# A change to a kernel

A Trainium2 kernel in raw Bass. Each change is traced through the code before it is run; then its result is given, and at the end why.

## The inputs

From the reference program:

~~~python
kernel_name = 'mk_perceiver_d1_seqx_r2_7542b3'
~~~

The reference program's inputs, by name, type and shape:

~~~text
x: float32 [2, 512, 512]
ctx_1024: float32 [2, 8192, 512]
L0_xattn_w_q: float32 [512, 512]
L0_xattn_w_kv: float32 [512, 64]
L0_xattn_w_concat: float32 [512, 512]
L0_attn_w_qkv: float32 [512, 1536]
L0_attn_b_qkv: float32 [1536]
L0_attn_w_proj: float32 [512, 512]
L0_attn_b_proj: float32 [512]
L0_ffn_gate_w: float32 [512, 8]
L0_ffn_Wu: float32 [8, 512, 128]
L0_ffn_Wv: float32 [8, 512, 128]
L0_ffn_Wo: float32 [8, 128, 512]
~~~

## The kernel

This version passes the check below. Parts that the changes do not touch are left out, as marked.

~~~python
from contextlib import ExitStack
import concourse.bass as bass
from concourse import mybir
ALU = mybir.AluOpType
ACT = mybir.ActivationFunctionType
F32 = mybir.dt.float32
F32R = mybir.dt.float32r
F16 = mybir.dt.float16
BF16 = mybir.dt.bfloat16
I32 = mybir.dt.int32
AX = mybir.AxisListType.X
P = 128
N_BANK = 512
DH = 32
SHIFT_UNIT = 64.0
EPS_LN = 1e-5
EPS_Z = 1e-8
EXPONENT_BITS = 0x7F800000
GAP_LIMIT = 60.0
def perceiver_block(nc, x, ctx_in, w_q, w_kv, w_concat, w_qkv, b_qkv, w_proj, b_proj, gate_w, w_u, w_v, w_o, out):
    B, L, D = x.shape
    M = ctx_in.shape[1]
    H = D // DH
    E, _, R = w_u.shape
    DC = D // P
    LT = L // P
    TT = B * LT
    NG = B * M // N_BANK
    GB = NG // B
    KT = M // P
    UNITS = B * H
    STEPS = KT // 2
    NP = 8
    LEAD = 5
    SCALE = float(DH) ** -0.5
    CONSTS = 2 + 4 + 9 + E
    OC = 2 * DH + 1
    with ExitStack() as stack:
        def sb(name, shape, dt=F32):
            return stack.enter_context(nc.sbuf_tensor(name, shape, dt))
        def sem(name):
            return stack.enter_context(nc.semaphore(name))
        psum = stack.enter_context(nc.psum_tensor("psum", [P, 8, N_BANK], F32))
        resid = sb("resid", [P, TT, D])
        wkv_hi = sb("wkv_hi", [P, DC, 4 * DH], F32R)
        with ExitStack() as same:
            wkv_sb = same.enter_context(nc.sbuf_tensor("wkv_sb", [P, DC, 4, DH], F32))
        wkv_lo = sb("wkv_lo", [P, DC, 4 * DH], F32R)
        ident = sb("ident", [P, P])
        blockmask = sb("blockmask", [P, P + 4])
        bn6 = sb("bn6", [P, TT, 6])
# ... lines 52 to 74 left out
        with ExitStack() as same:
            arena = same.enter_context(nc.sbuf_tensor("arena", [P, 176 * 256 + 64], F32))
        def parts_of_arena(prefix, blocks, holder):
            made, at = {}, 0
            for kib, size in list(blocks.items()) + [(176.25, 0)]:
                if kib > at:
                    holder.enter_context(nc.sbuf_tensor("%s_gap%d" % (prefix, at), [P, int((kib - at) * 256)], F32))
                if size:
                    made[kib] = holder.enter_context(nc.sbuf_tensor("%s_%d" % (prefix, kib), [P, size * 256], F32R))
                at = kib + size
            return made
# ... lines 86 to 89 left out
        def region(kib, shape, dt=F32):
            n = 1
            for s in shape:
                n *= s
            size = 4 if dt == F32 else 2
            a = arena[:, int(kib * 256):int(kib * 256) + n * size // 4]
            if size == 2:
                a = a.bitcast(dt)
            names = "abcd"[:len(shape)]
            if len(shape) == 1:
                return a
            return a.rearrange("p (%s) -> p %s" % (" ".join(names), " ".join(names)), **dict(zip(names, shape)))
        featT = region(160.25, [DC, TT * P])
        def chunks(part, n):
            return part[:].rearrange("p (a n) -> p a n", a=n)
# ... lines 105 to 133 left out
        feat_hi = chunks(late_parts[160.25], DC)
        feat_lo = chunks(late_parts[56], DC)
        wu_at, wv_at, wo_at = (0, 8), (32, 40), (16, 48)
        def experts_of(part):
            return part[:].rearrange("p (e c r) -> p e c r", e=E // 2, c=DC)
        wu_sb, wv_sb = ([region(k, [E // 2, DC, R]) for k in at] for at in (wu_at, wv_at))
        wu_lo, wv_lo = ([experts_of(late_parts[k]) for k in at] for at in (wu_at, wv_at))
        wu_hi, wv_hi = ([experts_of(late_parts[k]) for k in at] for at in ((80, 88), (96, 104)))
        wo_sb = [region(k, [E // 2, D]) for k in wo_at]
        wo_lo = [chunks(late_parts[k], E // 2) for k in wo_at]
        wo_hi = [chunks(late_parts[k], E // 2) for k in (112, 120)]
# ... lines 145 to 150 left out
        ela = region(138, [2, N_BANK])
        elb = region(142, [1, N_BANK])
        la = region(144, [TT, D])
        bproj_sb = sb("bproj_sb", [P, D])
        bq_sb = sb("bq_sb", [P, DC])
        gate_sb = sb("gate_sb", [P, DC, E])
        lg = sb("lg", [P, TT, E])
        gate = sb("gate", [P, TT, E])
        gmax = sb("gmax", [P, TT])
        gsum = sb("gsum", [P, TT])
        ge = sb("ge", [P, TT, E])
        cmpa = region(24, [TT * E, E])
        cmpb = region(26, [TT * E, E])
# ... lines 164 to 166 left out
        ffe = region(137, [2, N_BANK])
        fft = region(141, [2, N_BANK])
        ffs = late_parts[128][:].rearrange("p (h s n) -> p h s n", h=2, s=2)
        ffs_hi, ffs_lo = ffs[:, 0], ffs[:, 1]
        names = """x_loaded wq_loaded wkv_loaded ctx_loaded0 ctx_loaded1 ctx_loaded2 ctx_loaded3 consts_ready
            dve_link act_link bn_done std_done xn_ready xT_tp xT_copied q_mm q_copied
            ctx_tp ctxT_copied ctxT_split wkv_split ext_ready key_hi unit_rows kv_mm kv_copied stat_done kparts_ready v_scaled q_ready qparts_loaded0 qparts_loaded1 wc_loaded v_tp v_hi v_copied
            max_scores max_read shift_cols shift_tp shift_ready shift_loaded shift_final q_hi qpos_ready qneg_ready box_mm box_hi_ready box_ready box_read box_loaded gap_ready gap_count flag_ready
            scores_ready exp_done lo_ready prob_slot_free out_slot_free heads_ready sums_done
            late_loaded concat_tp concat_copied concat_mm concat_added ffnw_loaded bias_loaded
            qkv_q qkv_qexp qkv_qdone qkv_k qkv_kb qkv_kexp qkv_kdone qkv_v qkv_vdone state_mm state_done
            la_mm la_done la_tp la_copied proj_mm proj_added
            xT_split wqkv_high wqkv_split wproj_high wproj_split ffnw_high ffnw_split la_split
            logit_mm logit_done gate_exp gate_done ffn_u ffn_v ffn_exp ffn_s ffn_s_hi ffn_s_split ffn_y ffn_added out_done""".split()
        s = {n: sem(n) for n in names}
        x_loaded, wq_loaded, wkv_loaded, consts_ready = (s[n] for n in ("x_loaded", "wq_loaded", "wkv_loaded", "consts_ready"))
        ctx_loaded = [s[f"ctx_loaded{i}"] for i in range(4)]
        x_dram = x.rearrange("b (t p) d -> p (b t) d", p=P)
        out_dram = out.rearrange("b (t p) d -> p (b t) d", p=P)
        ctx_dram = ctx_in.rearrange("b m d -> (b m) d").rearrange("(g t p) d -> g p t d", p=P, t=4)
        block = stack.enter_context(nc.Block())
        @block.sync
        def _(sp):
            def load(dst, src, signal):
                return sp.dma_start(dst, src).then_inc(signal, 16)
            load(resid[:], x_dram, x_loaded)
            for c in range(4):
# ... lines 194 to 232 left out
            sp.dma_start(bq_sb[:], b_qkv[0:D].rearrange("(c p) -> p c", p=P), allow_slow_non_contiguous=True)\
                .then_inc(s["bias_loaded"], 16)
            load(gate_sb[:], gate_w.rearrange("(c p) e -> p c e", p=P), s["bias_loaded"])
            sp.wait_ge(s["heads_ready"], TT)
# ... lines 237 to 249 left out
            for t in range(TT):
                sp.wait_ge(s["ffn_added"], (E - 1) * TT + t + 1)
                load(out_dram[:, t], resid[:, t], s["out_done"])
            sp.wait_ge(s["out_done"], 16 * TT)
        @block.gpsimd
        def _(pool):
            done = [0]
            def step(ins):
                done[0] += 1
                ins.then_inc(consts_ready, 1)
                pool.wait_ge(consts_ready, done[0])
            step(nc.gpsimd.memset(ident[:], 0.0))
            step(nc.gpsimd.affine_select(out=ident[:], in_=ident[:], compare_op=ALU.not_equal, fill=1.0, base=0,
                                         pattern=[[-1, P]], channel_multiplier=1))
            step(nc.gpsimd.memset(kparts[3 * DH:3 * DH + 2, 0:M], SHIFT_UNIT))
            step(nc.gpsimd.memset(ones[:], 1.0))
            step(nc.gpsimd.memset(zeros[:], 0.0))
            step(nc.gpsimd.memset(boxw[:], 0.0))
            step(nc.gpsimd.memset(blockmask[:], 0.0))
            for j in range(4):
                rows = slice(DH * j, DH * (j + 1))
                step(nc.gpsimd.memset(blockmask[rows, DH * j:DH * (j + 1)], 1.0))
                step(nc.gpsimd.memset(blockmask[rows, P + j:P + j + 1], 1.0))
            step(nc.gpsimd.memset(lower[:], 0.0))
            for e in range(1, E):
                step(nc.gpsimd.memset(lower[:, e, 0:e], 1.0))
            assert done[0] == CONSTS
            pool.wait_ge(s["v_tp"], KT // 16)
            nc.gpsimd.memset(kparts[3 * DH:3 * DH + 2, M:2 * M], SHIFT_UNIT).then_inc(s["unit_rows"], 1)
        @block.scalar
        def _(act):
            def layernorm_std(k):
                act.wait_ge(s["bn_done"], k + 1)
                nc.scalar.activation(std[:], mv[:, :, 1], ACT.Sqrt).then_inc(s["std_done"], 1)
# ... lines 284 to 291 left out
            def copy_context(c, group):
                for half in range(2):
                    act.wait_ge(s["ctx_tp"], group * 2 + (half + 1))
                    if half == 0:
                        act.wait_ge(s["kv_mm"], group + 1)
                    nc.scalar.copy(ctxT_hi[:, c % 2, 2 * half:2 * half + 2, :],
                                   psum[:, 2 * half:2 * half + 2, :]).then_inc(s["ctxT_copied"], 1)
            def copy_keys(c, group):
                act.wait_ge(s["kv_mm"], group + 3)
                nc.scalar.activation(kvT[:, bass.ds(group * N_BANK, N_BANK)], psum[:, 4 + c % 2, :], ACT.Copy,
                                     accum_out=kstat[:, 2, bass.ds(group, 1)]).then_inc(s["kv_copied"], 1)
            def some(start, size):
                return slice(start, start + size) if isinstance(start, int) else bass.ds(start, size)
            def scale_keys(b, start, size):
                keys = some(start, size)
                nc.scalar.activation(kparts[0:3 * DH, keys], kvT[0:3 * DH, keys], ACT.Copy,
                                     scale=kinv[0:3 * DH, b:b + 1]).then_inc(s["key_hi"], 1)
            def scale_values(i, j):
                keys = slice((4 * i + j) * N_BANK, (4 * i + j + 1) * N_BANK) if isinstance(i, int) else \
                    bass.ds(i * (4 * N_BANK) + j * N_BANK, N_BANK)
                turn = slice(i, i + 1) if isinstance(i, int) else bass.ds(i, 1)
                nc.scalar.activation(vT[0][DH * j:DH * (j + 1), turn].rearrange("p i n -> p (i n)"), kvT[3 * DH:4 * DH, keys],
                                     ACT.Copy, scale=kinv[3 * DH:4 * DH, 0:1]).then_inc(s["v_scaled"], 1)
# ... lines 315 to 338 left out
            def queries_above(b):
                if b:
                    act.wait_ge(s["box_mm"], b * DC)
                nc.scalar.activation(qpos, qT[:, b * DC:(b + 1) * DC], ACT.Relu, scale=qpow[:, b:b + 1])\
                    .then_inc(s["qpos_ready"], 1)
            def queries_high(b):
                cs = slice(b * DC, (b + 1) * DC)
                nc.scalar.activation(qhi[:, cs], qT[:, cs], ACT.Copy, scale=qpow[:, b:b + 1]).then_inc(s["q_hi"], 1)
            def values_high(i):
                act.wait_ge(s["v_tp"], i + 1)
                nc.scalar.copy(v_sb[:, 16 * i:16 * (i + 1), 0:DH].rearrange("p (j t) d -> p j t d", j=4),
                               psum[:, (i + 4) % 8, :].rearrange("p (t j d) -> p j t d", t=4, j=4)).then_inc(s["v_hi"], 1)
            def bound_high(b):
                act.wait_ge(s["box_mm"], (b + 1) * DC)
                if b:
                    act.wait_ge(s["q_ready"], 1)
                nc.scalar.copy(box_hi[b][0:4], psum[0:4, b * DC:(b + 1) * DC, :]).then_inc(s["box_hi_ready"], 1)
            act.wait_ge(s["ext_ready"], 1)
            queries_above(0)
# ... lines 358 to 373 left out
            act.wait_ge(consts_ready, CONSTS)
            nc.scalar.activation(warm[:, 0:1], ident[:, 0:1], ACT.Exp).then_inc(s["act_link"], 1)
            def exp_round(step0):
                for j in range(NP):
                    act.wait_ge(s["scores_ready"], step0 + (j + 1))
                    act.wait_ge(s["prob_slot_free"], step0 + (j + 1))
                    sl = 2 * (j % 2)
                    nc.scalar.activation(prob[:, j], psum[:, sl:sl + 2, :].rearrange("p a n -> p (a n)"),
                                         ACT.Exp, scale=SCALE).then_inc(s["exp_done"], 1)
            def copy_sums(u, slot):
                act.wait_ge(s["prob_slot_free"], u * STEPS + (STEPS + NP))
                nc.scalar.copy(sums[:, bass.ds(u, 1)].rearrange("p u t c -> p (u t c)"),
                               psum[:, 4 + slot, 0:LT * OC]).then_inc(s["out_slot_free"], 1)
            def exp_unit(u, before=None):
                exp_round(u * STEPS)
                if before is not None:
                    copy_sums(*before)
                with act.Fori(1, STEPS // NP) as i:
                    exp_round(i * NP + u * STEPS)
# ... lines 393 to 398 left out
            for i in range(TT):
                act.wait_ge(s["concat_tp"], i + 1)
                nc.scalar.activation(featT[:, :, i * P:(i + 1) * P],
                                     psum[:, i % 2, :].rearrange("p (c q) -> p c q", c=DC), ACT.Copy,
                                     scale=vpow[:, i // LT:i // LT + 1]).then_inc(s["concat_copied"], 1)
            act.wait_ge(s["late_loaded"], 64)
            for part in range(3):
                nc.scalar.copy(wqkv_hi[part], wqkv_sb[part])\
                    .then_inc(s["wqkv_high"], 1)
            nc.scalar.copy(wproj_hi, wproj_sb).then_inc(s["wproj_high"], 1)
            layernorm_std(1)
            for i in range(2 * DC):
                b, c = divmod(i, DC)
                act.wait_ge(s["xT_tp"], 2 * DC + i + 1)
                nc.scalar.copy(feat_hi[:, c, b * L:(b + 1) * L], psum[:, i, :]).then_inc(s["xT_copied"], 1)
            act.wait_ge(s["bias_loaded"], 64)
            for i in range(2 * DC):
                b, c = divmod(i, DC)
# ... lines 417 to 421 left out
            for t in range(TT):
# ... lines 423 to 425 left out
                else:
                    act.wait_ge(s["qkv_kdone"], max(t - 1, 1))
                nc.scalar.activation(ela[:, t % 2], kf[:, t], ACT.Exp).then_inc(s["qkv_kexp"], 1)
            act.wait_ge(s["ffnw_loaded"], 16 * (2 * E + 2))
            act.wait_ge(s["la_mm"], TT)
            for i in range(TT):
# ... lines 432 to 434 left out
                if i < E:
                    half, e = divmod(i, E // 2)
                    for high, loaded in ((wu_hi, wu_sb), (wv_hi, wv_sb), (wo_hi, wo_sb)):
                        nc.scalar.copy(high[half][:, e], loaded[half][:, e]).then_inc(s["ffnw_high"], 1)
            layernorm_std(2)
            for i in range(2 * DC):
                b, c = divmod(i, DC)
                act.wait_ge(s["xT_tp"], 4 * DC + i + 1)
                nc.scalar.copy(feat_hi[:, c, b * L:(b + 1) * L], psum[:, i, :]).then_inc(s["xT_copied"], 1)
            act.wait_ge(s["logit_done"], 1)
            nc.scalar.activation(ge[:], lg[:], ACT.Exp).then_inc(s["gate_exp"], 1)
            def products_high(i):
                act.wait_ge(s["ffn_s"], i + 1)
                if i >= 2:
                    act.wait_ge(s["ffn_y"], (i - 1) * LT)
                nc.scalar.copy(ffs_hi[:, i % 2], fft[:, i % 2]).then_inc(s["ffn_s_hi"], 1)
            for i in range(E * B):
                act.wait_ge(s["ffn_u"], i + 1)
                if i >= 2:
                    act.wait_ge(s["ffn_s"], i - 1)
                nc.scalar.activation(ffe[:, i % 2], psum[:, i % 2, :], ACT.Sigmoid).then_inc(s["ffn_exp"], 1)
                if i:
                    products_high(i - 1)
            products_high(E * B - 1)
        @block.vector
        def _(dve):
            n = [0]
            def link(ins):
                n[0] += 1
                ins.then_inc(s["dve_link"], 1)
                dve.wait_ge(s["dve_link"], n[0])
            def layernorm(k, dst):
                for t in range(TT):
                    last = nc.vector.bn_stats(bn6[:, t], resid[:, t])
                link(last)
                for t in range(TT):
                    last = nc.vector.bn_aggr(mv[:, t], bn6[:, t])
                link(last)
                nc.vector.tensor_scalar(mv[:, :, 1], mv[:, :, 1], EPS_LN, None, ALU.add).then_inc(s["bn_done"], 1)
                dve.wait_ge(s["std_done"], k + 1)
                link(nc.vector.reciprocal(rstd[:], std[:]))
                for t in range(TT):
                    nc.vector.tensor_scalar(dst[:, t], resid[:, t], mv[:, t, 0:1], rstd[:, t:t + 1],
                                            ALU.subtract, ALU.mult).then_inc(s["xn_ready"], 1)
            dve.wait_ge(x_loaded, 16)
            layernorm(0, xnorm)
            dve.wait_ge(wkv_loaded, 64)
            wkv_flat = wkv_sb[:].rearrange("p c a n -> p c (a n)")
            link(nc.vector.tensor_copy(wkv_hi[:], wkv_flat))
            nc.vector.tensor_tensor(wkv_lo[:], wkv_flat, wkv_hi[:].bitcast(F32), ALU.subtract).then_inc(s["wkv_split"], 1)
            def split_context(c, group):
                for half in range(2):
                    dve.wait_ge(s["ctxT_copied"], group * 2 + (half + 1))
                    fs = slice(2 * half, 2 * half + 2)
                    nc.vector.tensor_tensor(ctxT_lo[:, c % 2, fs, :], psum[:, fs, :], ctxT_hi[:, c % 2, fs, :].bitcast(F32),
                                            ALU.subtract).then_inc(s["ctxT_split"], 1)
            def extremes(group):
                dve.wait_ge(s["kv_copied"], group + 1)
                src = kvT[:, bass.ds(group * N_BANK, N_BANK)]
                nc.vector.tensor_reduce(kstat[:, 0, bass.ds(group, 1)], src, AX, ALU.max)
                nc.vector.tensor_reduce(kstat[:, 1, bass.ds(group, 1)], src, AX, ALU.min).then_inc(s["stat_done"], 1)
            def key_low(b, start, size, count):
                dve.wait_ge(s["key_hi"], count)
                keys = slice(start, start + size) if isinstance(start, int) else bass.ds(start, size)
                return nc.vector.scalar_tensor_tensor(kparts[DH:2 * DH, keys], kvT[DH:2 * DH, keys],
                                                      kinv[DH:2 * DH, b:b + 1], kparts[DH:2 * DH, keys],
                                                      ALU.mult, ALU.subtract)
# ... lines 502 to 534 left out
            def queries_below(b):
                if b:
                    dve.wait_ge(s["box_mm"], b * DC)
                nc.vector.tensor_scalar(qneg, qT[:, b * DC:(b + 1) * DC], qpow[:, b:b + 1], 0.0, ALU.mult, ALU.min)\
                    .then_inc(s["qneg_ready"], 1)
# ... lines 540 to 565 left out
            def queries_low(b):
                cs = slice(b * DC, (b + 1) * DC)
                dve.wait_ge(s["q_hi"], b + 1)
                nc.vector.scalar_tensor_tensor(qlo[:, cs], qT[:, cs], qpow[:, b:b + 1], qhi[:, cs],
                                               ALU.mult, ALU.subtract).then_inc(s["q_ready"], 1)
            def value_low(i):
                dve.wait_ge(s["v_hi"], i + 1)
                tiles = slice(16 * i, 16 * (i + 1))
                v_of = v_sb[:, tiles].rearrange("p (j t) c -> p j t c", j=4)
                nc.vector.tensor_tensor(v_of[:, :, :, DH:2 * DH], psum[:, (i + 4) % 8, :].rearrange("p (t j d) -> p j t d", t=4, j=4),
                                        v_of[:, :, :, 0:DH], ALU.subtract).then_inc(s["v_copied"], 1)
            def bound(b):
                dve.wait_ge(s["box_hi_ready"], b + 1)
                nc.vector.tensor_tensor(box_lo[b][0:4], psum[0:4, b * DC:(b + 1) * DC, :], box_hi[b][0:4], ALU.subtract)\
                    .then_inc(s["box_ready"], 1)
                nc.vector.tensor_reduce(gap[DH:DH + 4, b:b + 1], psum[DH:DH + 4, b * DC:(b + 1) * DC, :].rearrange("p a n -> p (a n)"),
                                        AX, ALU.max).then_inc(s["box_read"], 1)
# ... lines 583 to 602 left out
            with dve.If(dve.value_load(go_general[0:1, 0:1], min_val=0, max_val=1) > 0):
# ... lines 604 to 620 left out
                nc.vector.scalar_tensor_tensor(shift_lo[:], psum[:, 0, 0:P], -1.0 / SHIFT_UNIT, shift_hi[:],
                                               ALU.mult, ALU.subtract).then_inc(s["shift_ready"], 1)
            with dve.Fori(0, UNITS * STEPS // NP) as i:
                for j in range(0, NP, 2):
# ... lines 625 to 638 left out
                                            sum_rec[:, us, t:t + 1].broadcast_to([P, H, DH]), ALU.mult)\
                        .then_inc(s["heads_ready"], 1)
            for t in range(TT):
                dve.wait_ge(s["concat_mm"], t + 1)
                nc.vector.tensor_tensor(resid[:, t], psum[:, 2 + t % 2, :], resid[:, t], ALU.add)\
                    .then_inc(s["concat_added"], 1)
            dve.wait_ge(s["concat_added"], TT)
            layernorm(1, xn2)
            def low_part(dst, src, high):
                return nc.vector.tensor_tensor(dst, src, high.bitcast(F32), ALU.subtract)
            def split_tokens(k):
                for i in range(2 * DC):
                    b, c = divmod(i, DC)
                    cols = slice(b * L, (b + 1) * L)
                    dve.wait_ge(s["xT_copied"], 2 * DC * k + i + 1)
                    low_part(feat_lo[:, c, cols], psum[:, i, :], feat_hi[:, c, cols]).then_inc(s["xT_split"], 1)
            def split_wqkv(part):
                dve.wait_ge(s["wqkv_high"], part + 1)
                low_part(wqkv_lo[part], wqkv_sb[part], wqkv_hi[part]).then_inc(s["wqkv_split"], 1)
            split_wqkv(0)
            split_tokens(1)
            split_wqkv(1)
            split_wqkv(2)
            dve.wait_ge(s["wproj_high"], 1)
            low_part(wproj_lo, wproj_sb, wproj_hi).then_inc(s["wproj_split"], 1)
            dve.wait_ge(s["bias_loaded"], 64)
            for i in range(2 * DC):
                b, c = divmod(i, DC)
                dve.wait_ge(s["qkv_qexp"], i + 1)
                link(nc.vector.tensor_scalar(elb[:, 0], psum[:, i % 2, :], bq_sb[:, c:c + 1], 0.0, ALU.add, ALU.max))
                nc.vector.scalar_tensor_tensor(qf[:, c, b * L:(b + 1) * L], ela[:, i % 2], 1.0, elb[:, 0],
                                               ALU.min, ALU.add).then_inc(s["qkv_qdone"], 1)
                dve.wait_ge(s["qkv_qdone"], i + 1)
            link(nc.vector.memset(vf[:, :, :, P:P + 1], 1.0))
            for t in range(TT):
                dve.wait_ge(s["qkv_k"], t + 1)
                nc.vector.tensor_tensor(kf[:, t], psum[:, 2 + t % 2, :], bias_kv[:, 0:D], ALU.add).then_inc(s["qkv_kb"], 1)
                dve.wait_ge(s["qkv_v"], t + 1)
                nc.vector.tensor_tensor(vf[:, t, :, 0:P], psum[:, 4 + t % 2, :].rearrange("p (c n) -> p c n", c=DC),
# ... lines 678 to 696 left out
                    last = nc.vector.tensor_tensor(
                        la[:, t, a * 256:(a + 1) * 256].rearrange("p (c j d) -> p c j d", c=2, j=4),
                        o[:, a, :, 0:P].rearrange("p c (j d) -> p c j d", j=4),
                        zden[:, a].rearrange("p c (j o) -> p c j o", o=1).broadcast_to([P, 2, 4, DH]), ALU.mult)
                last.then_inc(s["la_done"], 1)
                dve.wait_ge(s["la_done"], t + 1)
            for t in range(TT):
                nc.vector.tensor_tensor(resid[:, t], resid[:, t], bproj_sb[:], ALU.add).then_inc(s["dve_link"], 1)
                n[0] += 1
            dve.wait_ge(s["dve_link"], n[0])
            def add_projection(t):
                dve.wait_ge(s["proj_mm"], t + 1)
                nc.vector.tensor_tensor(resid[:, t], psum[:, 6 + t % 2, :], resid[:, t], ALU.add)\
                    .then_inc(s["proj_added"], 1)
            for t in range(TT):
                cols = slice(t * P, (t + 1) * P)
                dve.wait_ge(s["la_copied"], t + 1)
                low_part(feat_lo[:, :, cols], psum[:, 4 + t % 2, :].rearrange("p (c q) -> p c q", c=DC), feat_hi[:, :, cols])\
                    .then_inc(s["la_split"], 1)
                if t:
                    add_projection(t - 1)
                if t < E:
                    dve.wait_ge(s["ffnw_high"], 3 * (t + 1))
                    half, e = divmod(t, E // 2)
                    for low, loaded, high in ((wu_lo, wu_sb, wu_hi), (wv_lo, wv_sb, wv_hi), (wo_lo, wo_sb, wo_hi)):
                        last = low_part(low[half][:, e], loaded[half][:, e], high[half][:, e])
                    last.then_inc(s["ffnw_split"], 1)
            add_projection(TT - 1)
            dve.wait_ge(s["proj_added"], TT)
            layernorm(2, xn2)
            split_tokens(2)
            dve.wait_ge(consts_ready, CONSTS)
            dve.wait_ge(s["logit_mm"], 1)
            link(nc.vector.tensor_copy(lg[:], psum[:, 7, 0:TT * E].rearrange("p (t e) -> p t e", e=E)))
            flat = lg[:].rearrange("p t e -> p (t e)")
            for e in range(E):
                le = lg[:, :, e:e + 1].broadcast_to([P, TT, E])
                ca = cmpa.rearrange("p (t e) j -> p t e j", e=E)[:, :, e, :]
                cb = cmpb.rearrange("p (t e) j -> p t e j", e=E)[:, :, e, :]
                nc.vector.tensor_tensor(ca, lg[:], le, ALU.is_gt)
# ... lines 737 to 742 left out
            nc.vector.tensor_tensor(lg[:], lg[:], gmax[:].rearrange("p (t o) -> p t o", o=1).broadcast_to([P, TT, E]),
                                    ALU.subtract).then_inc(s["logit_done"], 1)
            dve.wait_ge(s["gate_exp"], 1)
            link(nc.vector.tensor_tensor(gate[:], ge[:], rank[:], ALU.mult))
            link(nc.vector.tensor_reduce(gsum[:], gate[:], AX, ALU.add))
            link(nc.vector.reciprocal(gsum[:], gsum[:]))
            link(nc.vector.tensor_tensor(gate[:], gate[:],
                                         gsum[:].rearrange("p (t o) -> p t o", o=1).broadcast_to([P, TT, E]), ALU.mult))
            def add_experts(i):
                e, b = divmod(i, B)
                for t in range(LT):
                    k = i * LT + t
                    dve.wait_ge(s["ffn_y"], k + 1)
                    tok = b * LT + t
                    if e:
                        dve.wait_ge(s["ffn_added"], k - B * LT + 1)
                    nc.vector.scalar_tensor_tensor(resid[:, tok], psum[:, 4 + k % 4, :], gate[:, tok, e:e + 1],
                                                   resid[:, tok], ALU.mult, ALU.add).then_inc(s["ffn_added"], 1)
            for i in range(E * B):
                dve.wait_ge(s["ffn_exp"], i + 1)
                if i >= 2:
                    dve.wait_ge(s["ffn_s_hi"], i - 1)
                link(nc.vector.tensor_tensor(fft[:, i % 2], psum[:, i % 2, :], ffe[:, i % 2], ALU.mult))
                dve.wait_ge(s["ffn_v"], i + 1)
                nc.vector.tensor_tensor(fft[:, i % 2], psum[:, 2 + i % 2, :], fft[:, i % 2], ALU.mult)\
                    .then_inc(s["ffn_s"], 1)
                dve.wait_ge(s["ffn_s_hi"], i + 1)
                low_part(ffs_lo[:, i % 2], fft[:, i % 2], ffs_hi[:, i % 2]).then_inc(s["ffn_s_split"], 1)
                if i >= 1:
                    add_experts(i - 1)
            add_experts(E * B - 1)
        @block.tensor
        def _(pe):
            def transpose_tokens(k, src):
                for i in range(2 * DC):
                    b, c = divmod(i, DC)
                    if c == 0:
                        pe.wait_ge(s["xn_ready"], k * TT + (b + 1) * LT)
                    for t in range(LT):
                        last = nc.tensor.transpose(psum[:, i, t * P:(t + 1) * P],
                                                   src[:, b * LT + t, c * P:(c + 1) * P], ident[:])
                    last.then_inc(s["xT_tp"], 1)
# ... lines 785 to 796 left out
            pe.sem_inc(s["kv_mm"], 2)
            def transpose_context(c, loaded, copied):
                pe.wait_ge(ctx_loaded[c], loaded)
                for half in range(2):
                    if copied is not None:
                        pe.wait_ge(s["ctxT_split"], copied + half)
                    for cc in range(2):
                        for t in range(4):
                            f = 2 * half + cc
                            last = nc.tensor.transpose(psum[:, f, t * P:(t + 1) * P],
                                                       ctx_ring[:, c, t, f * P:(f + 1) * P], ident[:])
                    last.then_inc(s["ctx_tp"], 1)
            def multiply_context(c, copied, free):
                pe.wait_ge(s["ctxT_split"], copied)
                if free is not None:
                    pe.wait_ge(s["kv_copied"], free)
                products = [(w, t, f) for f in range(DC) for w, t in ((wkv_hi, ctxT_hi), (wkv_hi, ctxT_lo), (wkv_lo, ctxT_hi))]
                for n, (w, t, f) in enumerate(products):
                    last = nc.tensor.matmul(psum[:, 4 + c % 2, :], w[:, f], t[:, c % 2, f, :],
                                            start=(n == 0), stop=(n == len(products) - 1))
                last.then_inc(s["kv_mm"], 1)
# ... lines 818 to 836 left out
            def transpose_values(banks):
                for i in banks:
                    b, turn = divmod(i, KT // 16)
                    for t in range(4):
                        last = nc.tensor.transpose(psum[:, (i + 4) % 8, t * P:(t + 1) * P], vT[b][:, turn, t * P:(t + 1) * P],
                                                   ident[:])
                    last.then_inc(s["v_tp"], 1)
            def bound(b):
                pe.wait_ge(s["qneg_ready"], b + 1)
                pe.wait_ge(s["qpos_ready"], b + 1)
                for c in range(DC):
                    nc.tensor.matmul(psum[0:DH + 4, b * DC + c, :], boxw[:, b, 0], qpos[:, c], start=True, stop=False)
                    nc.tensor.matmul(psum[0:DH + 4, b * DC + c, :], boxw[:, b, 1], qneg[:, c], start=False, stop=True)\
                        .then_inc(s["box_mm"], 1)
# ... lines 851 to 888 left out
            def scores(b, h, step, j, count):
                pe.wait_ge(s["exp_done"], count)
                q = qparts[0:3 * DH + 2, bass.ds(h + b * H, 1), :].rearrange("p u q -> p (u q)")
                for a in range(2):
                    keys = kparts[0:3 * DH + 2, bass.ds(step * (2 * P) + (b * M + a * P), P)]
                    last = nc.tensor.matmul(psum[:, 2 * (j % 2) + a, :], keys, q, start=True, stop=True)
                last.then_inc(s["scores_ready"], 1)
            def values(b, step, j, pairs_done, slot, last_step):
                if j % 2 == 0:
                    pe.wait_ge(s["lo_ready"], pairs_done)
                hi = prob[:, j].bitcast(BF16).rearrange("p (n two) -> p n two", two=2)[:, :, 1]
                for a in range(2):
                    v = v_sb[:, bass.ds(step * 2 + (b * KT + a), 1), :].rearrange("p k c -> p (k c)")
                    for t in range(LT):
                        q = slice(a * N_BANK + t * P, a * N_BANK + (t + 1) * P)
                        for part, lhs in enumerate((hi[:, q], prob_lo[:, j, q])):
                            mm = nc.tensor.matmul(psum[:, 4 + slot, t * OC:(t + 1) * OC], lhs, v, start=False,
                                                  stop=(last_step and a == 1 and part == 1), skip_group_check=True)
                mm.then_inc(s["prob_slot_free"], 1)
# ... lines 908 to 912 left out
                def round_of_steps(i, last_round):
                    for j in range(NP):
                        step = i * NP + j
                        count = u * STEPS + step
                        if not (last_round and j >= NP - LEAD):
                            scores(b, h, step + LEAD, j + LEAD, count + (LEAD + 1))
                        elif nxt is not None:
                            scores(nxt[0], nxt[1], j - (NP - LEAD), j + LEAD, count + (LEAD + 1))
                        values(b, step, j, u * (STEPS // 2) + i * (NP // 2) + (j // 2 + 1), slot, last_round and j == NP - 1)
# ... lines 922 to 934 left out
            def token_products(src_rows, dst, weights, cols, signal):
                for c in range(DC):
                    last = nc.tensor.matmul(dst, featT[:, c, src_rows], weights[:, c, cols],
                                            start=(c == 0), stop=(c == DC - 1))
                last.then_inc(signal, 1)
            def split_products(dst, left, right, signal):
                pairs = [(left[0](c), right[0](c)) for c in range(DC)] + [(left[0](c), right[1](c)) for c in range(DC)] + \
                    [(left[1](c), right[0](c)) for c in range(DC)]
                for n, (l, r) in enumerate(pairs):
                    last = nc.tensor.matmul(dst, l, r, start=(n == 0), stop=(n == len(pairs) - 1))
                last.then_inc(signal, 1)
            def parts(high, low, cols):
                return lambda c: high[:, c, cols], lambda c: low[:, c, cols]
            def concat(t):
                pe.wait_ge(s["concat_copied"], t + 1)
                if t >= 2:
                    pe.wait_ge(s["concat_added"], t - 1)
                token_products(slice(t * P, (t + 1) * P), psum[:, 2 + t % 2, :], wc_sb, slice(0, D), s["concat_mm"])
            for t in range(TT):
# ... lines 954 to 984 left out
            for i in range(2 * DC):
                b, c = divmod(i, DC)
                pe.wait_ge(s["qkv_kdone"], (b + 1) * LT)
                pe.wait_ge(s["qkv_vdone"], (b + 1) * LT)
                if i >= 2:
                    pe.wait_ge(s["state_done"], i - 1)
# ... lines 991 to 1004 left out
            def project(t):
                pe.wait_ge(s["la_split"], t + 1)
                if t >= 2:
                    pe.wait_ge(s["proj_added"], t - 1)
                split_products(psum[:, 6 + t % 2, :], parts(feat_hi, feat_lo, slice(t * P, (t + 1) * P)),
                               parts(wproj_hi, wproj_lo, slice(0, D)), s["proj_mm"])
# ... lines 1011 to 1016 left out
                last.then_inc(s["la_tp"], 1)
                if t:
                    project(t - 1)
            project(TT - 1)
            transpose_tokens(2, xn2)
            pe.wait_ge(s["xT_split"], 4 * DC)
            for t in range(TT):
                pairs = [(f, c) for c in range(DC) for f in (feat_hi.bitcast(F32), feat_lo.bitcast(F32))]
                for n, (f, c) in enumerate(pairs):
                    last = nc.tensor.matmul(psum[:, 7, t * E:(t + 1) * E], f[:, c, t * P:(t + 1) * P],
                                            gate_sb[:, c, :], start=(n == 0), stop=(n == len(pairs) - 1))
            last.then_inc(s["logit_mm"], 1)
            pe.wait_ge(s["ffnw_split"], E)
            pe.wait_ge(s["logit_done"], 1)
            def expert_out(i):
                e, b = divmod(i, B)
                pe.wait_ge(s["ffn_s_split"], i + 1)
                half, k_half = divmod(e, E // 2)
                high, low = wo_hi[half][:, k_half, :], wo_lo[half][:, k_half, :]
                for t in range(LT):
                    k = i * LT + t
                    if k >= 4:
                        pe.wait_ge(s["ffn_added"], k - 3)
                    rows = slice(t * P, (t + 1) * P)
                    dst = psum[:, 4 + k % 4, :]
                    nc.tensor.matmul(dst, ffs_hi[:, i % 2, rows], high, start=True, stop=False)
                    nc.tensor.matmul(dst, ffs_hi[:, i % 2, rows], low, start=False, stop=False)
                    nc.tensor.matmul(dst, ffs_lo[:, i % 2, rows], high, start=False, stop=True).then_inc(s["ffn_y"], 1)
            for i in range(E * B):
                e, b = divmod(i, B)
                if i >= 2:
                    pe.wait_ge(s["ffn_s"], i - 1)
                half, k_half = divmod(e, E // 2)
                for bank, high, low, signal in ((0, wu_hi, wu_lo, s["ffn_u"]), (2, wv_hi, wv_lo, s["ffn_v"])):
                    split_products(psum[:, bank + i % 2, :], parts(high[half][:, k_half], low[half][:, k_half], slice(0, R)),
                                   parts(feat_hi, feat_lo, slice(b * L, (b + 1) * L)), signal)
                if i:
                    expert_out(i - 1)
            expert_out(E * B - 1)
_INS = ['x', 'ctx_1024', 'L0_xattn_w_q', 'L0_xattn_w_kv', 'L0_xattn_w_concat', 'L0_attn_w_qkv', 'L0_attn_b_qkv',
        'L0_attn_w_proj', 'L0_attn_b_proj', 'L0_ffn_gate_w', 'L0_ffn_Wu', 'L0_ffn_Wv', 'L0_ffn_Wo']
_OUTS = [((2, 512, 512), 'float32')]
def kernel(**inputs):
    import numpy as _np
    import concourse.bacc as _bacc
# ... lines 1062 to 1065 left out
    for name in _INS:
        a = _np.ascontiguousarray(inputs[name])
        arrays[f"in_{name}_dram"] = a
        args.append(nc.dram_tensor(f"in_{name}_dram", a.shape, _mybir.dt.from_np(a.dtype), kind="ExternalInput").ap())
    for i, (shape, dtype) in enumerate(_OUTS):
        dt = _mybir.dt.from_np(_np.dtype(dtype))
        args.append(nc.dram_tensor(f"out_{i}_dram", shape, dt, kind="ExternalOutput").ap())
# ... lines 1073 to 1077 left out
~~~

## The check

Each version is built for the chip and then run in the instruction-level simulator with its race detector on. The run must end, and the outputs must be finite and agree with the reference within bounds. A version can fail by a data race, a semaphore race, a deadlock, NaN or inf, wrong values, a read of memory that it has not written, or a refusal by the build. The simulator fills memory that was never written with NaN and refuses most reads of bytes that still belong to an earlier tile.

## Change 1, to the kernel above

~~~diff
--- before.py
+++ after.py
@@ -154,6 +154,9 @@
         bproj_sb = sb("bproj_sb", [P, D])
         bq_sb = sb("bq_sb", [P, DC])
         gate_sb = sb("gate_sb", [P, DC, E])
+        gate_hi = sb("gate_hi", [P, DC, E], F32R)
+        gate_lo = sb("gate_lo", [P, DC, E], F32R)
+        lg_rows = region(145, [B, N_BANK])
         lg = sb("lg", [P, TT, E])
         gate = sb("gate", [P, TT, E])
         gmax = sb("gmax", [P, TT])
@@ -177,7 +180,7 @@
             qkv_q qkv_qexp qkv_qdone qkv_k qkv_kb qkv_kexp qkv_kdone qkv_v qkv_vdone state_mm state_done
             la_mm la_done la_tp la_copied proj_mm proj_added
             xT_split wqkv_high wqkv_split wproj_high wproj_split ffnw_high ffnw_split la_split
-            logit_mm logit_done gate_exp gate_done ffn_u ffn_v ffn_exp ffn_s ffn_s_hi ffn_s_split ffn_y ffn_added out_done""".split()
+            gate_high gate_split logit_rows logit_rows_copied logit_tp logit_read logit_done gate_exp gate_done ffn_u ffn_v ffn_sigmoid ffn_s ffn_s_hi ffn_s_split ffn_y ffn_added out_done""".split()
         s = {n: sem(n) for n in names}
         x_loaded, wq_loaded, wkv_loaded, consts_ready = (s[n] for n in ("x_loaded", "wq_loaded", "wkv_loaded", "consts_ready"))
         ctx_loaded = [s[f"ctx_loaded{i}"] for i in range(4)]
@@ -406,6 +409,8 @@
                 nc.scalar.copy(wqkv_hi[part], wqkv_sb[part])\
                     .then_inc(s["wqkv_high"], 1)
             nc.scalar.copy(wproj_hi, wproj_sb).then_inc(s["wproj_high"], 1)
+            act.wait_ge(s["bias_loaded"], 64)
+            nc.scalar.copy(gate_hi[:], gate_sb[:]).then_inc(s["gate_high"], 1)
             layernorm_std(1)
             for i in range(2 * DC):
                 b, c = divmod(i, DC)
@@ -441,19 +446,26 @@
                 b, c = divmod(i, DC)
                 act.wait_ge(s["xT_tp"], 4 * DC + i + 1)
                 nc.scalar.copy(feat_hi[:, c, b * L:(b + 1) * L], psum[:, i, :]).then_inc(s["xT_copied"], 1)
-            act.wait_ge(s["logit_done"], 1)
-            nc.scalar.activation(ge[:], lg[:], ACT.Exp).then_inc(s["gate_exp"], 1)
+            for b in range(B):
+                act.wait_ge(s["logit_rows"], b + 1)
+                nc.scalar.copy(lg_rows[0:E, b], psum[0:E, 6 + b, :]).then_inc(s["logit_rows_copied"], 1)
             def products_high(i):
                 act.wait_ge(s["ffn_s"], i + 1)
                 if i >= 2:
                     act.wait_ge(s["ffn_y"], (i - 1) * LT)
                 nc.scalar.copy(ffs_hi[:, i % 2], fft[:, i % 2]).then_inc(s["ffn_s_hi"], 1)
-            for i in range(E * B):
+            def sigmoid(i):
                 act.wait_ge(s["ffn_u"], i + 1)
                 if i >= 2:
                     act.wait_ge(s["ffn_s"], i - 1)
-                nc.scalar.activation(ffe[:, i % 2], psum[:, i % 2, :], ACT.Sigmoid).then_inc(s["ffn_exp"], 1)
-                if i:
+                nc.scalar.activation(ffe[:, i % 2], psum[:, i % 2, :], ACT.Sigmoid).then_inc(s["ffn_sigmoid"], 1)
+            sigmoid(0)
+            products_high(0)
+            act.wait_ge(s["logit_done"], 1)
+            nc.scalar.activation(ge[:], lg[:], ACT.Exp).then_inc(s["gate_exp"], 1)
+            for i in range(1, E * B):
+                sigmoid(i)
+                if i >= 2:
                     products_high(i - 1)
             products_high(E * B - 1)
         @block.vector
@@ -463,10 +475,10 @@
                 n[0] += 1
                 ins.then_inc(s["dve_link"], 1)
                 dve.wait_ge(s["dve_link"], n[0])
+            def statistics(t):
+                return nc.vector.bn_stats(bn6[:, t], resid[:, t])
             def layernorm(k, dst):
-                for t in range(TT):
-                    last = nc.vector.bn_stats(bn6[:, t], resid[:, t])
-                link(last)
+                link(statistics(TT - 1))
                 for t in range(TT):
                     last = nc.vector.bn_aggr(mv[:, t], bn6[:, t])
                 link(last)
@@ -477,6 +489,8 @@
                     nc.vector.tensor_scalar(dst[:, t], resid[:, t], mv[:, t, 0:1], rstd[:, t:t + 1],
                                             ALU.subtract, ALU.mult).then_inc(s["xn_ready"], 1)
             dve.wait_ge(x_loaded, 16)
+            for t in range(TT - 1):
+                statistics(t)
             layernorm(0, xnorm)
             dve.wait_ge(wkv_loaded, 64)
             wkv_flat = wkv_sb[:].rearrange("p c a n -> p c (a n)")
@@ -642,7 +656,9 @@
                 dve.wait_ge(s["concat_mm"], t + 1)
                 nc.vector.tensor_tensor(resid[:, t], psum[:, 2 + t % 2, :], resid[:, t], ALU.add)\
                     .then_inc(s["concat_added"], 1)
-            dve.wait_ge(s["concat_added"], TT)
+                dve.wait_ge(s["concat_added"], t + 1)
+                if t < TT - 1:
+                    statistics(t)
             layernorm(1, xn2)
             def low_part(dst, src, high):
                 return nc.vector.tensor_tensor(dst, src, high.bitcast(F32), ALU.subtract)
@@ -659,6 +675,10 @@
             split_tokens(1)
             split_wqkv(1)
             split_wqkv(2)
+            dve.wait_ge(s["gate_high"], 1)
+            low_part(gate_lo[:], gate_sb[:], gate_hi[:]).then_inc(s["gate_split"], 1)
+            for t in range(TT):
+                link(nc.vector.tensor_tensor(resid[:, t], resid[:, t], bproj_sb[:], ALU.add))
             dve.wait_ge(s["wproj_high"], 1)
             low_part(wproj_lo, wproj_sb, wproj_hi).then_inc(s["wproj_split"], 1)
             dve.wait_ge(s["bias_loaded"], 64)
@@ -700,14 +720,16 @@
                         zden[:, a].rearrange("p c (j o) -> p c j o", o=1).broadcast_to([P, 2, 4, DH]), ALU.mult)
                 last.then_inc(s["la_done"], 1)
                 dve.wait_ge(s["la_done"], t + 1)
-            for t in range(TT):
-                nc.vector.tensor_tensor(resid[:, t], resid[:, t], bproj_sb[:], ALU.add).then_inc(s["dve_link"], 1)
-                n[0] += 1
-            dve.wait_ge(s["dve_link"], n[0])
             def add_projection(t):
                 dve.wait_ge(s["proj_mm"], t + 1)
                 nc.vector.tensor_tensor(resid[:, t], psum[:, 6 + t % 2, :], resid[:, t], ALU.add)\
                     .then_inc(s["proj_added"], 1)
+            def split_expert(k):
+                dve.wait_ge(s["ffnw_high"], 3 * (k + 1))
+                half, e = divmod(k, E // 2)
+                for low, loaded, high in ((wu_lo, wu_sb, wu_hi), (wv_lo, wv_sb, wv_hi), (wo_lo, wo_sb, wo_hi)):
+                    last = low_part(low[half][:, e], loaded[half][:, e], high[half][:, e])
+                last.then_inc(s["ffnw_split"], 1)
             for t in range(TT):
                 cols = slice(t * P, (t + 1) * P)
                 dve.wait_ge(s["la_copied"], t + 1)
@@ -715,19 +737,39 @@
                     .then_inc(s["la_split"], 1)
                 if t:
                     add_projection(t - 1)
-                if t < E:
-                    dve.wait_ge(s["ffnw_high"], 3 * (t + 1))
-                    half, e = divmod(t, E // 2)
-                    for low, loaded, high in ((wu_lo, wu_sb, wu_hi), (wv_lo, wv_sb, wv_hi), (wo_lo, wo_sb, wo_hi)):
-                        last = low_part(low[half][:, e], loaded[half][:, e], high[half][:, e])
-                    last.then_inc(s["ffnw_split"], 1)
+                    dve.wait_ge(s["proj_added"], t)
+                    statistics(t - 1)
+                if 1 <= t <= 2:
+                    split_expert(t - 1)
             add_projection(TT - 1)
             dve.wait_ge(s["proj_added"], TT)
             layernorm(2, xn2)
             split_tokens(2)
+            def add_experts(i):
+                e, b = divmod(i, B)
+                for t in range(LT):
+                    k = i * LT + t
+                    dve.wait_ge(s["ffn_y"], k + 1)
+                    tok = b * LT + t
+                    if e:
+                        dve.wait_ge(s["ffn_added"], k - B * LT + 1)
+                    nc.vector.scalar_tensor_tensor(resid[:, tok], psum[:, 4 + k % 4, :], gate[:, tok, e:e + 1],
+                                                   resid[:, tok], ALU.mult, ALU.add).then_inc(s["ffn_added"], 1)
+            def expert_products(i):
+                dve.wait_ge(s["ffn_sigmoid"], i + 1)
+                if i >= 2:
+                    dve.wait_ge(s["ffn_s_hi"], i - 1)
+                link(nc.vector.tensor_tensor(fft[:, i % 2], psum[:, i % 2, :], ffe[:, i % 2], ALU.mult))
+                dve.wait_ge(s["ffn_v"], i + 1)
+                nc.vector.tensor_tensor(fft[:, i % 2], psum[:, 2 + i % 2, :], fft[:, i % 2], ALU.mult)\
+                    .then_inc(s["ffn_s"], 1)
+                dve.wait_ge(s["ffn_s_hi"], i + 1)
+                low_part(ffs_lo[:, i % 2], fft[:, i % 2], ffs_hi[:, i % 2]).then_inc(s["ffn_s_split"], 1)
+            expert_products(0)
             dve.wait_ge(consts_ready, CONSTS)
-            dve.wait_ge(s["logit_mm"], 1)
-            link(nc.vector.tensor_copy(lg[:], psum[:, 7, 0:TT * E].rearrange("p (t e) -> p t e", e=E)))
+            dve.wait_ge(s["logit_tp"], 1)
+            nc.vector.tensor_copy(lg[:], psum[:, 7, 0:TT * E].rearrange("p (t e) -> p t e", e=E)).then_inc(s["logit_read"], 1)
+            dve.wait_ge(s["logit_read"], 1)
             flat = lg[:].rearrange("p t e -> p (t e)")
             for e in range(E):
                 le = lg[:, :, e:e + 1].broadcast_to([P, TT, E])
@@ -748,28 +790,11 @@
             link(nc.vector.reciprocal(gsum[:], gsum[:]))
             link(nc.vector.tensor_tensor(gate[:], gate[:],
                                          gsum[:].rearrange("p (t o) -> p t o", o=1).broadcast_to([P, TT, E]), ALU.mult))
-            def add_experts(i):
-                e, b = divmod(i, B)
-                for t in range(LT):
-                    k = i * LT + t
-                    dve.wait_ge(s["ffn_y"], k + 1)
-                    tok = b * LT + t
-                    if e:
-                        dve.wait_ge(s["ffn_added"], k - B * LT + 1)
-                    nc.vector.scalar_tensor_tensor(resid[:, tok], psum[:, 4 + k % 4, :], gate[:, tok, e:e + 1],
-                                                   resid[:, tok], ALU.mult, ALU.add).then_inc(s["ffn_added"], 1)
-            for i in range(E * B):
-                dve.wait_ge(s["ffn_exp"], i + 1)
-                if i >= 2:
-                    dve.wait_ge(s["ffn_s_hi"], i - 1)
-                link(nc.vector.tensor_tensor(fft[:, i % 2], psum[:, i % 2, :], ffe[:, i % 2], ALU.mult))
-                dve.wait_ge(s["ffn_v"], i + 1)
-                nc.vector.tensor_tensor(fft[:, i % 2], psum[:, 2 + i % 2, :], fft[:, i % 2], ALU.mult)\
-                    .then_inc(s["ffn_s"], 1)
-                dve.wait_ge(s["ffn_s_hi"], i + 1)
-                low_part(ffs_lo[:, i % 2], fft[:, i % 2], ffs_hi[:, i % 2]).then_inc(s["ffn_s_split"], 1)
-                if i >= 1:
-                    add_experts(i - 1)
+            for i in range(1, E * B):
+                if i % 2 == 1 and 2 <= (i + 3) // 2 < E:
+                    split_expert((i + 3) // 2)
+                expert_products(i)
+                add_experts(i - 1)
             add_experts(E * B - 1)
         @block.tensor
         def _(pe):
@@ -1020,16 +1045,20 @@
             project(TT - 1)
             transpose_tokens(2, xn2)
             pe.wait_ge(s["xT_split"], 4 * DC)
-            for t in range(TT):
-                pairs = [(f, c) for c in range(DC) for f in (feat_hi.bitcast(F32), feat_lo.bitcast(F32))]
-                for n, (f, c) in enumerate(pairs):
-                    last = nc.tensor.matmul(psum[:, 7, t * E:(t + 1) * E], f[:, c, t * P:(t + 1) * P],
-                                            gate_sb[:, c, :], start=(n == 0), stop=(n == len(pairs) - 1))
-            last.then_inc(s["logit_mm"], 1)
-            pe.wait_ge(s["ffnw_split"], E)
-            pe.wait_ge(s["logit_done"], 1)
+            pe.wait_ge(s["gate_split"], 1)
+            for b in range(B):
+                split_products(psum[0:E, 6 + b, :], parts(gate_hi, gate_lo, slice(0, E)),
+                               parts(feat_hi, feat_lo, slice(b * L, (b + 1) * L)), s["logit_rows"])
+            def transpose_logits():
+                pe.wait_ge(s["logit_rows_copied"], B)
+                for t in range(TT):
+                    last = nc.tensor.transpose(psum[:, 7, t * E:(t + 1) * E], lg_rows[0:E, t // LT, (t % LT) * P:(t % LT + 1) * P],
+                                               ident[0:E, 0:E])
+                last.then_inc(s["logit_tp"], 1)
             def expert_out(i):
                 e, b = divmod(i, B)
+                if i == 0:
+                    pe.wait_ge(s["logit_read"], 1)
                 pe.wait_ge(s["ffn_s_split"], i + 1)
                 half, k_half = divmod(e, E // 2)
                 high, low = wo_hi[half][:, k_half, :], wo_lo[half][:, k_half, :]
@@ -1047,11 +1076,14 @@
                 if i >= 2:
                     pe.wait_ge(s["ffn_s"], i - 1)
                 half, k_half = divmod(e, E // 2)
+                pe.wait_ge(s["ffnw_split"], e + 1)
                 for bank, high, low, signal in ((0, wu_hi, wu_lo, s["ffn_u"]), (2, wv_hi, wv_lo, s["ffn_v"])):
                     split_products(psum[:, bank + i % 2, :], parts(high[half][:, k_half], low[half][:, k_half], slice(0, R)),
                                    parts(feat_hi, feat_lo, slice(b * L, (b + 1) * L)), signal)
                 if i:
                     expert_out(i - 1)
+                else:
+                    transpose_logits()
             expert_out(E * B - 1)
 _INS = ['x', 'ctx_1024', 'L0_xattn_w_q', 'L0_xattn_w_kv', 'L0_xattn_w_concat', 'L0_attn_w_qkv', 'L0_attn_b_qkv',
         'L0_attn_w_proj', 'L0_attn_b_proj', 'L0_ffn_gate_w', 'L0_ffn_Wu', 'L0_ffn_Wv', 'L0_ffn_Wo']
~~~

### Trace

1. The hunks, in order.
 - SBUF: `gate_hi` and `gate_lo`, each [P, DC, E] F32R, and `lg_rows = region(145, [B, N_BANK])`.
 - Semaphores: `logit_mm` goes, `ffn_exp` becomes `ffn_sigmoid`, and `gate_high`, `gate_split`, `logit_rows`, `logit_rows_copied`, `logit_tp`, `logit_read` arrive.
 - Scalar: a `bias_loaded` wait and a gate copy before `layernorm_std(1)`; two logit row copies from banks 6 and 7; `sigmoid(0)` and `products_high(0)` come before the gate Exp; the loop starts at 1.
 - Vector: `statistics(t)` for seven tiles moves out of `layernorm` into three places; the gate low part; the `bproj_sb` adds move up; expert splits are spread out; `expert_products(0)` precedes the ranking.
 - Tensor: logits as [E, 512] rows in banks 6 and 7, then eight transposes to bank 7; a `ffnw_split` wait per expert; `logit_read` before `expert_out(0)`.

2. Sizes. The output gives B=2, L=D=512, hence DC=4, LT=4, TT=8. An 8 KiB `wu` half holds E/2·4·R floats, and an 8 KiB `wo` half holds E/2·512 floats, so E=8 and R=128. The new tensors take 128 bytes each per partition. The total cannot be formed, and growth is 256 bytes. The names come to about 115 semaphores, under the 256 on the core, of which some are reserved.

3. Does `lg_rows` overlap live data? It takes 2·512·4 = 4 KiB, 145 to 149. `fft` is 141 + 4 = 145, so it ends exactly there; `ffe` is 137 to 141; `ffs` is 128 to 136; `featT`/`feat_hi` starts at 160.25. `la` (144 to 160) does overlap. Its last readers are PE transposes before `project(TT - 1)`. The ACT write waits on `logit_rows`, signalled by later matmuls on the same engine, and the Trainium skill's TensorE page states that matmuls complete in program order. The place of `xn2` is left out, but its last readers are PE transposes too, ahead of `logit_rows`. Either placement is ordered.

4. Statistics. `layernorm(k)` now runs `link(statistics(TT - 1))`, then aggregates `bn6[:, 0..7]`.
 - k=0: tiles 0..6 come after `x_loaded` 16, tile 7 in `layernorm`.
 - k=1: trip t adds `concat_mm` t, waits `concat_added` t+1, and computes tile t for t<7. Tile 7 is waited for at 8 and computed in `layernorm`.
 - k=2: trip t=1 adds projection 0, waits `proj_added` 1, takes tile 0; t=7 takes tile 6; `add_projection(7)`, wait 8, tile 7.
 Every tile is covered after its final value. The link on tile 7 stands behind the seven earlier instructions of the strict FIFO queue. Overwriting `bn6` follows the previous linked `bn_aggr`.

5. Is the bproj add early enough, late enough and loaded? It comes after `layernorm(1)` has read `resid`; `split_tokens(1)` waits on `xT_copied` 16, which follows PE transposes waiting on all `xn_ready`, so those reads are complete. It precedes the projection adds, so `layernorm(2)` sees x + bias + projection. The DVE `bias_loaded` wait now stands below the adds. However, `dve.wait_ge(s["gate_high"], 1)` stands above, and ACT issues that copy only after `bias_loaded` 64. The load is covered transitively. Each add is linked.

6. Can the earlier ACT wait on `bias_loaded` hang? The printed bias loads, `bq_sb` and `gate_sb`, are issued before SP waits on `heads_ready`; ACT arrives after `late_loaded` 64. The other two loads are on unprinted lines. Nothing printed makes them depend on `std_done` or later events.

7. Row logits. Left is `gate_hi[:, c, 0:8]`, [128, 8]; right is `feat[:, c, 512 columns]`, [128, 512]; output is [8, 512] in one bank. All operands are F32R, twelve matmuls, start on the first and stop on the last. Banks 6 and 7 were last used by transposes whose ACT and DVE readers end before `xT_split` 16 (8 from each split), awaited as `4 * DC`. `gate_split` 1 covers both gate parts. Dropping low×low leaves an error near fp32 rounding, too small to disturb the ranking except at a near tie.

8. Transposes. Input [8, 128] with `ident[0:8, 0:8]` gives [128, 8] at columns 8t..8t+7. For t=5 the source is b=1, columns 128..255, which are tokens 640..767, the same as tile 5. `logit_rows_copied` 2 guards both the SBUF bytes and the bank 7 rows read by ACT. DVE reads bank 7 after `logit_tp`. `expert_out(0)` writes banks 4..7 only after `logit_read` 1; bank 6's reader ended with `logit_rows_copied` 2. No two engines meet in a bank.

9. Is there a cycle at the start of the experts? PE runs u,v for i=0 after `ffnw_split` 1 (DVE split at t=1), then the transposes. ACT: row copies, `sigmoid(0)` on `ffn_u` 1, `products_high(0)` on `ffn_s` 1. DVE: `expert_products(0)` needs `ffn_sigmoid` 1, `ffn_v` 1, `ffn_s_hi` 1; all come without a gate result. DVE then reads the logits and signals `logit_done`; ACT is waiting there and gives `gate_exp`. DVE finishes the gate.

10. Second and middle trips. PE i=1 writes banks 1 and 3, then `expert_out(0)` for k=0..3 with no `ffn_added` wait. PE i=2 needs `ffn_s` 1 and `ffnw_split` 2, both present. ACT at i=2 runs `sigmoid(2)`, then `products_high(1)`; DVE in trip 1 waits for `ffn_s_hi` 2 and gets it, then adds expert 0. PE `expert_out(1)` waits `ffn_added` 1..4, given by that add. Trip 3 repeats this one step on. ACT's `products_high` runs for 0, then 1..14 in the loop, then 15: once each.

11. Deferred splits. `(i + 3) // 2` at i=1,3,5,7,9,11 gives 2,3,4,5,6,7; i=13 gives 8 and is refused. With 0 and 1 earlier, `ffnw_split` reaches 8. Expert e is split at DVE trip 2e-3 before its products; PE needs it at 2e, while DVE's first dependence on PE's u for 2e is in trip 2e-1. For e=7: split at 11, needed at 14. Each split waits `ffnw_high` 3(k+1), so PE's reads of the high parts follow too. Low parts lie in place over the loaded weights; slices of other experts are disjoint. `cmpa` and `cmpb` at 24 to 28 miss `wo` at 16 to 24 and `wu`, `wv`, `ffs`, `fft`. Remaining ranking lines are left out.

12. Reuse in the expert loop. `fft[0]` at i=2 waits `ffn_s_hi` 1; `ffe[0]` waits `ffn_s` 1; `ffs_hi[0]` waits `ffn_y` 4. Output tile t waits `ffn_added` 56+t+1, matching k=56+tok. `gate` is final, by link, before `add_experts(0)`. A leftover use of `logit_mm` in unprinted lines is not indicated.

13. No fault was found. The riskiest new access is the transposed logits in bank 7 against `expert_out(0)`, closed by `pe.wait_ge(s["logit_read"], 1)`; next is the early bproj read, closed by `dve.wait_ge(s["gate_high"], 1)`. Remaining doubt lies in unprinted load order and space. The forecast is a pass.

Verdict before the run: it passes the check (chance of passing: 84 in 100).

### Result

The version passed the check.

## Why change 1 passed

A near version deadlocked:

~~~text
DeadlockException: Deadlock detected!
simulate(): machine quiescent with 11 timeline(s) still parked — deadlock:
  Core 0: DVE waits for ACT, ACT waits for DVE.
  The program has branches, so an instruction said to be still to come may never run.
  Core 0: DVE is stuck at I-2739 (TensorTensor, kernel.py:758): ffn_exp (Sem204) is 0 and must be >= 1. ACT I-1322 (Activation, kernel.py:463) would add 1, but comes 2 instructions after I-1320, where ACT is stuck; 15 more instructions would add to it.
[cut]
~~~

From that version to this one (the hunks that bear on the fault; 2 others are left out):

~~~diff
--- before.py
+++ after.py
@@ -450,6 +450,4 @@
                 act.wait_ge(s["logit_rows"], b + 1)
                 nc.scalar.copy(lg_rows[0:E, b], psum[0:E, 6 + b, :]).then_inc(s["logit_rows_copied"], 1)
-            act.wait_ge(s["logit_done"], 1)
-            nc.scalar.activation(ge[:], lg[:], ACT.Exp).then_inc(s["gate_exp"], 1)
             def products_high(i):
                 act.wait_ge(s["ffn_s"], i + 1)
@@ -457,10 +455,16 @@
                     act.wait_ge(s["ffn_y"], (i - 1) * LT)
                 nc.scalar.copy(ffs_hi[:, i % 2], fft[:, i % 2]).then_inc(s["ffn_s_hi"], 1)
-            for i in range(E * B):
+            def sigmoid(i):
                 act.wait_ge(s["ffn_u"], i + 1)
                 if i >= 2:
                     act.wait_ge(s["ffn_s"], i - 1)
-                nc.scalar.activation(ffe[:, i % 2], psum[:, i % 2, :], ACT.Sigmoid).then_inc(s["ffn_exp"], 1)
-                if i:
+                nc.scalar.activation(ffe[:, i % 2], psum[:, i % 2, :], ACT.Sigmoid).then_inc(s["ffn_sigmoid"], 1)
+            sigmoid(0)
+            products_high(0)
+            act.wait_ge(s["logit_done"], 1)
+            nc.scalar.activation(ge[:], lg[:], ACT.Exp).then_inc(s["gate_exp"], 1)
+            for i in range(1, E * B):
+                sigmoid(i)
+                if i >= 2:
                     products_high(i - 1)
             products_high(E * B - 1)
~~~

The easiest place to break was the first expert trip. The vector queue now issues `expert_products(0)` before it ranks the logits. That call waits for `ffn_sigmoid` 1 and `ffn_s_hi` 1, and `logit_done` is signalled only later on the same queue.

This version puts `sigmoid(0)` and `products_high(0)` ahead of `act.wait_ge(s["logit_done"], 1)`. Both vector waits can therefore be met, after which the ranking signals `logit_done` and Scalar runs the gate `Exp`.

In the near version `act.wait_ge(s["logit_done"], 1)` stood ahead of every sigmoid. The message has DVE stuck on a TensorTensor with `ffn_exp` 0 and at least 1 needed, and the ACT Activation I-1322 that would add it two instructions behind I-1320. The message does not name I-1320, but it says that ACT waits for DVE, and the only DVE signal awaited just ahead of that sigmoid is `logit_done`, at the gate `Exp`. The rename to `ffn_sigmoid` plays no part.

Moving `sigmoid(0)` alone would leave `dve.wait_ge(s["ffn_s_hi"], i + 1)` unmet at i = 0, so `products_high(0)` has to move too (by the code, not run). The deciding rule comes from the code and the message: a queue held at a wait issues nothing behind it.

On a chip. No chip run of this version is shown, and a pass in the simulator leaves that open.

The trace in hindsight. The forecast was right. Step 9 decided it: it lists the three signals that `expert_products(0)` needs and finds that none depends on a gate result. Step 2's "about 115" semaphores recounts to 111. Step 11's dependence in trip 2e-1 holds, because `products_high(2e-1)` follows `sigmoid(2e)`. The pass settles for the simulator the doubts in step 6 (two bias loads on left-out lines), step 2 (space total) and step 12 (a hidden use of `logit_mm`). Step 3 on the place of `xn2` and step 11 on the ranking lines rested partly on left-out lines.

To carry over. When work on one in-order queue is moved ahead of a signal it gives, list every wait in the moved work and check that the partner queue issues each matching increment before its own wait for that signal.
